# A change to a kernel

A Trainium2 kernel in raw Bass. Each change is traced through the code before it is run; then its result is given, and at the end why.

## The inputs

The reference program's inputs, by name, type and shape:

~~~text
L0_attn_x: float32 [8, 512, 128]
L0_attn_qkv_w: float32 [384, 128]
L0_attn_qkv_b: float32 [384]
L0_attn_proj_w: float32 [128, 128]
L0_attn_proj_b: float32 [128]
L0_ffn_Wqkv: float32 [6, 128, 3072]
L0_ffn_q_scale: float32 [6, 64]
L0_ffn_k_scale: float32 [6, 64]
L0_ffn_Wo: float32 [6, 1024, 128]
L0_ffn_ln_g: float32 [6, 128]
L0_ffn_ln_b: float32 [6, 128]
L0_ffn_W1: float32 [6, 128, 682]
L0_ffn_b1: float32 [6, 682]
L0_ffn_W2: float32 [6, 341, 128]
L0_ffn_b2: float32 [6, 128]
~~~

## The kernel

This version passes the check below. Parts that the changes do not touch are left out, as marked.

~~~python
import numpy as np
import concourse.bass as bass
from concourse import mybir
from contextlib import ExitStack
F32 = mybir.dt.float32
BF16 = mybir.dt.bfloat16
ALU = mybir.AluOpType
ACT = mybir.ActivationFunctionType
AX = mybir.AxisListType
D = 128
B = 8
S = 512
T = S // 128
HEADS = 16
LAYERS = 6
HD = D // HEADS
A_SCALE = 1.0 / float(np.sqrt(HD))
ROWS = 64
WD = 64
INNER = HEADS * WD
WIN = 32
# ... lines 22 to 25 left out
FF = 341
FC = [128, 128, FF - 256]
EPS = 1e-5
NVEC = 9
def flat(ap):
    return ap.rearrange("p a b -> p (a b)")
def program(nc, xT, a_wT, a_b, a_pT, a_pb, a_rope, win_rope, masks, ident_in,
            wqkv, wo, w1, w2, vecs, qk_scale, outT):
    ctx = ExitStack()
    with ctx:
        def sem(name):
            return ctx.enter_context(nc.semaphore(name))
# ... lines 38 to 41 left out
        x1 = sb(ctx, "x1", [128, B, S])
        xres = sb(ctx, "xres", [128, B + 1, S])
        xn = sb(ctx, "xn", [128, B, S])
        ident = sb(ctx, "ident", [128, 128])
# ... lines 46 to 68 left out
        def alone(engine):
            engine.sem_inc(waited, 1)
        def ln_copy(act, src, b0, shift):
            for k in range(2):
                if shift:
                    act.activation(ln_x[0:64, k, :], src[0:64, b0 + k, :], ACT.Copy)
                    act.activation(ln_x[64:128, k, 1:S], src[64:128, b0 + k, 0:S - 1], ACT.Copy).then_inc(ln_x_ready, 1)
                else:
                    act.activation(ln_x[:, k, :], src[:, b0 + k, :], ACT.Copy).then_inc(ln_x_ready, 1)
# ... lines 78 to 100 left out
        def ln_finish(dve, dst, b0, v, gain=None, bias=None):
# ... lines 102 to 107 left out
            if gain is not None:
                for k in range(2):
                    dve.wait_ge(ln_n_ready, v + k + 1 - 2 * B)
                    dve.tensor_scalar(dst[:, b0 + k, :], ln_n[:, k, :], gain, bias, ALU.mult, ALU.add).then_inc(ln_done, 1)
            dve.wait_ge(ln_done, v + 2)
            alone(dve)
# ... lines 114 to 125 left out
        part = ExitStack()
# ... lines 127 to 129 left out
        w_proj_a = sb(part, "w_proj_a", [128, D])
        bias_proj = sb(part, "bias_proj", [128, 1])
# ... lines 132 to 134 left out
        rot_a = sb(part, "rot_a", [128, T, 2 * D])
        rot_b = sb(part, "rot_b", [128, T, 2 * D])
        rest = sb(part, "rest", [128, T, 2 * D])
        qk_st = sb(part, "qk_st", [128, 2, T * HEADS, ROWS], BF16)
        qkT = sb(part, "qkT", [128, 2, 2, HEADS // 2, S], BF16)
        v_a = sb(part, "v_a", [128, 2, T, HEADS, 32])
# ... lines 141 to 143 left out
        mx_T = sb(part, "mx_T", [24, S], BF16)
        pT_a = [sb(part, f"pT_a{k}", [128, 4, S - 128 * k]) for k in range(T)]
        o_a = sb(part, "o_a", [128, 2, S])
        rs_a = sb(part, "rs_a", [128, T, 4])
        ao_t = sb(part, "ao_t", [128, T, D])
        ao_a = sb(part, "ao_a", [128, S])
        s1_psum = ps(part, "s1_psum", [128, 2, S])
        s2_psum = ps(part, "s2_psum", [128, 2, S])
        o_psum = ps(part, "o_psum", [128, 2, S])
        tr_psum = ps(part, "tr_psum", [128, 2, S], BF16)
        m_psum = ps(part, "m_psum", [128, S])
# ... lines 155 to 158 left out
        a_v = sem("a_v")
        a_rota = sem("a_rota")
        a_rotb = sem("a_rotb")
        a_rope_done = sem("a_rope_done")
# ... lines 163 to 168 stand in the diff
        s1_done = sem("s1_done")
        max_done = sem("max_done")
        mx_step = sem("mx_step")
        mt_in = sem("mt_in")
        s2_done = sem("s2_done")
        p_ready = sem("p_ready")
        pv_a = sem("pv_a")
        o_read = sem("o_read")
        ot_a = sem("ot_a")
        rs_ready = sem("rs_ready")
        ao_ready = sem("ao_ready")
        aot_done = sem("aot_done")
        aot_read = sem("aot_read")
        a_out = sem("a_out")
        a_done = sem("a_done")
        UNITS1 = [(0, [0, 1, 2, 3])] + [(1, [0, 1]), (1, [2, 3])] + [(j, [e]) for j in (2, 3) for e in range(4)]
        UNITS2 = [(k, [e]) for k in (0, 1) for e in range(4)] + [(2, [0, 1]), (2, [2, 3])] + [(3, [0, 1, 2, 3])]
        NQ = len(UNITS1)
        NU = 4 * NQ
        LAST = {3: 0, 7: 1, 9: 2, 10: 3}
        def unit(units, p):
            quad = p // NQ
            return (quad // 2, (quad + (units is UNITS2)) % 2) + units[p % NQ]
        Q_PARTS = (slice(0, 3), slice(4, 6), slice(3, 4))
        K_PARTS = (slice(2, 5), slice(1, 6, 4), slice(0, 1))
        MROW = 6 * HD
        def st_part(i, n):
            return qk_st[:, i, :, 0:MROW].rearrange("p t (r d) -> p t r d", d=HD)[:, :, (Q_PARTS, K_PARTS)[i][n], :]
        def by_head(tile, i):
            return tile[:, :, :].rearrange("p j (h d) -> p j h d", d=HD)[:, :, HEADS * i:HEADS * i + HEADS, :]
        def spread(ap, reps):
            return ap.unsqueeze(3).broadcast_to([128, T, HEADS, reps, HD])
        def places(ap):
            return ap.rearrange("p (j h) r d -> p j h r d", h=HEADS)
        def since(engine, semaphore, value):
# ... lines 204 to 222 stand in the diff
                sp.dma_start(x1[:, :, :], xT).then_inc(x_in, 16)
                sp.dma_start(ident[:, :], ident_in).then_inc(const_in, 16)
                sp.dma_start(mask_f[:, :], masks).then_inc(const_in, 16)
                sp.dma_start(w_qkv_a[:, :], a_wT).then_inc(const_in, 16)
                sp.dma_start(bias_a[:, :], a_b.partition_broadcast(128)).then_inc(const_in, 16)
# ... lines 228 to 241 stand in the diff
                pool.memset(mean_w[:, :], 1.0 / D).then_inc(const_ready, 1)
                pool.memset(eps_col[:, :], EPS).then_inc(const_ready, 1)
                pool.memset(v_a[:, :, :, :, :], 1.0).then_inc(const_ready, 1)
                pool.memset(qk_st[:, 0, :, :], 0.0).then_inc(const_ready, 1)
                pool.memset(qk_st[:, 1, :, :], -1.0).then_inc(const_ready, 1)
                pool.wait_ge(const_in, 7 * 16)
# ... lines 248 to 254 stand in the diff
                        pool.tensor_copy(v_a[:, 1 - parity, :, :, 0:HD],
                                         qkv_a[:, :, 2 * D:3 * D].rearrange("p j (h d) -> p j h d", d=HD)).then_inc(a_v, 1)
                    if prep:
                        s = t + 2
                        half = HD // 2
                        qk = qkv_a[:, :, 0:2 * D].rearrange("p j (h d) -> p j h d", d=HD)
                        ra = rot_a[:, :, :].rearrange("p j (h d) -> p j h d", d=HD)
                        rb = rot_b[:, :, :].rearrange("p j (h d) -> p j h d", d=HD)
                        def table(i, lo, hi):
                            return rope_a[:, :, i, lo:hi].unsqueeze(2).broadcast_to([128, T, 2 * HEADS, hi - lo])
                        pool.wait_ge(a_qkv, 4 * s + 4)
                        since(pool, parts_ready, 2 * s)
                        alone(pool)
                        pool.tensor_tensor(ra, qk, table(0, 0, HD), ALU.mult).then_inc(a_rota, 1)
                        pool.tensor_tensor(rb[:, :, :, 0:half], qk[:, :, :, half:HD], table(1, half, HD), ALU.mult).then_inc(a_rotb, 1)
                        pool.tensor_tensor(rb[:, :, :, half:HD], qk[:, :, :, 0:half], table(1, 0, half), ALU.mult).then_inc(a_rotb, 1)
                        pool.wait_ge(a_rota, s + 1)
# ... lines 272 to 278 stand in the diff
                            pool.tensor_tensor(by_head(rest, i), by_head(rot_a, i),
                                               places(st_part(i, 0))[:, :, :, 0, :], ALU.subtract).then_inc(rest_ready, 1)
                        pool.wait_ge(rest_ready, 2 * s + 2)
# ... lines 282 to 289 stand in the diff
                                               places(st_part(i, 1))[:, :, :, 0, :], ALU.subtract).then_inc(parts_ready, 1)
                slots(pool, slot)
            @block.scalar
            def _(act):
                act.wait_ge(x_in, 16)
                act.wait_ge(const_ready, 7)
                with act.Fori(0, B // 2) as pair:
# ... lines 297 to 357 stand in the diff
                    b0 = pair * 2
                    ln_scalar(act, x1, b0, b0 + B, ln_bank)
            @block.tensor
            def _(pe):
                pe.wait_ge(const_in, 7 * 16)
                pe.wait_ge(const_ready, 7)
                with pe.Fori(0, B // 2) as pair:
# ... lines 365 to 395 stand in the diff
                        if one:
                            for i, e in enumerate(es1):
                                ins = nc.tensor.matmul(s1_psum[:, p % 2, w1 * i + w1 - 128:w1 * i + w1], ident_bf[:, :],
                                                       mask_bf[:, 0:128], start=False, stop=e == es1[-1])
                            ins.then_inc(s1_done, 1)
                        if two:
                            for i, e in enumerate(es2):
# ... lines 403 to 420 stand in the diff
                        pe.wait_ge(o_read, 4 * t + quad + 3)
                        if quad == 0 and prep:
                            pe.wait_ge(a_qkv, 4 * (t + 3))
                        elif quad == 0:
                            pe.wait_ge(a_done, t + 1)
                        else:
                            pe.wait_ge(ao_ready, 4 * t + quad + 4)
                        alone(pe)
                        for j in range(T):
                            ins = nc.tensor.transpose(m_psum[:, 128 * j:128 * j + 128], o_a[:, quad % 2, 128 * j:128 * j + 128],
                                                      ident[:, :])
                        ins.then_inc(ot_a, 1)
                    def fill(at, n, g):
                        since(pe, tr_read, fills + at)
                        alone(pe)
                        pr = 4 * g + 2 * (n % 2)
                        for c in range(2):
                            for j in range(T):
                                r = HEADS * j + 2 * (pr + c)
                                ins = nc.tensor.transpose(tr_psum[:, c, 128 * j:128 * j + 128],
# ... lines 441 to 448 stand in the diff
                        ins.then_inc(tr_done, 1)
                    def project(j):
                        if j == 0:
                            pe.wait_ge(a_x, t + 3)
                            since(pe, a_done, t + 1)
                        else:
                            pe.wait_ge(a_qkv, 4 * (t + 2) + j)
# ... lines 456 to 500 stand in the diff
                    b0 = pair * 2
                    ln_tensor(pe, b0 + B, ln_bank)
            @block.vector
            def _(dve):
# ... lines 505 to 507 left out
                with dve.Fori(0, B // 2) as pair:
                    b0 = pair * 2
                    ln_vector(dve, xn, b0, b0, ln_bank)
                dve.sem_inc(a_done, 1)
                dve.sem_inc(ao_ready, 4)
                dve.sem_inc(o_read, 2)
# ... lines 514 to 536 stand in the diff
                        if step % 2 == 0:
                            src = m if step == 0 else rest4
                            ins = dve.tensor_copy(parts[:, :, :, step // 2, :], src)
                        else:
                            src = m if step == 1 else rest4
                            ins = dve.tensor_tensor(rest4, src, parts[:, :, :, step // 2, :], ALU.subtract)
                        ins.then_inc(mx_step, 1)
                    def normalise(quad):
                        g, par = quad // 2, (quad + 1) % 2
                        dve.wait_ge(ot_a, 4 * t + quad + 3)
                        dve.wait_ge(ao_ready, 4 * t + quad + 4)
                        alone(dve)
                        o = m_psum[:, :].rearrange("p (j e d) -> p j e d", j=T, e=4)
                        dve.reciprocal(rs_a[:, :, :], o[:, :, :, HD]).then_inc(rs_ready, 1)
                        dve.wait_ge(rs_ready, 4 * t + quad + 1)
                        alone(dve)
# ... lines 553 to 582 stand in the diff
                    ln_vector(dve, xres, b0, b0 + B, ln_bank)
        part.close()
        part = ExitStack()
# ... lines 586 to 662 left out
        HW = HALF * WD
# ... lines 664 to 673 left out
        def stream(engine, l, step):
            for st in range(STEPS):
                step(HEAD, 0, l * B, st)
            with engine.Fori(1, B) as b:
                for st in range(STEPS):
                    step(BODY, b, l * B + b, st)
            for st in range(LAG):
                step(TAIL, B, l * B + B, st)
        with nc.Block() as block:
            @block.sync
            def _(sp):
                sp.dma_start(rope_base[:, :, :], win_rope).then_inc(base_in, 16)
                with sp.Fori(0, LAYERS) as l:
                    sp.wait_ge(attn_done, l * (B * T) + 1)
                    sp.dma_start(w_qkv[:, :], wqkv[l, :, :]).then_inc(attn_w_in, 16)
                    sp.dma_start(w_o[:, :, :], wo[l, :, :, :]).then_inc(attn_w_in, 16)
                    sp.dma_start(scale_bc[:, :], qk_scale[l, :].partition_broadcast(128)).then_inc(attn_w_in, 16)
                    sp.wait_ge(ffn_done, l * B + B)
                    sp.dma_start(vec[:, :], vecs[l, :, :]).then_inc(ffn_w_in, 16)
                    sp.dma_start(w_1[:, :], w1[l, :, :]).then_inc(ffn_w_in, 16)
                    sp.dma_start(w_2[:, :, :], w2[l, :, :, :]).then_inc(ffn_w_in, 16)
                with sp.Fori(0, B) as b:
                    sp.wait_ge(fin, b + 1)
                    sp.dma_start(outT[:, b, :], x1[:, b, :]).then_inc(out_done, 16)
                sp.wait_ge(out_done, 16 * B)
            @block.gpsimd
            def _(pool):
# ... lines 701 to 707 left out
                with pool.Fori(0, LAYERS) as l:
# ... lines 709 to 711 left out
                    with pool.Fori(0, B) as b:
                        base = (l * B + b) * STEPS
                        for i in range(STEPS):
# ... lines 715 to 717 left out
                            pool.tensor_tensor(flat(rots[:, k, :, :]), flat(rota[:, k, :, :]), flat(rotb[:, k, :, :]),
                                               ALU.add).then_inc(rots_ready, 1)
                            pool.wait_ge(ss_ready, n + 1)
                            alone(pool)
# ... lines 722 to 725 left out
            def _(act):
# ... lines 727 to 729 left out
                def copy_proj(base, i, q):
                    act.wait_ge(proj_done, 4 * (base + i) + q + 1)
                    dst = raw[:, i % 2, q, :] if q < 2 else flat(v_t[:, i % 4, 2 * q - 4:2 * q - 2, :])
                    act.activation(dst, pj_psum[:, q % 2, :], ACT.Copy).then_inc(proj_read, 1)
                def squares(base, i):
                    n = base + i
                    act.wait_ge(proj_read, 4 * n + 4)
                    act.activation(flat(sq[:, i % 2, :, :]), flat(raw[:, i % 2, :, :]), ACT.Square).then_inc(sq_ready, 1)
                def copy_t(base, i, q):
# ... lines 739 to 741 left out
                    act.activation(dst, t_psum[:, :].rearrange("p (c t) -> p c t", c=4), ACT.Copy).then_inc(t_read, 1)
                def exponentials(base, i):
                    act.wait_ge(sub_ready, base + i + 1)
                    act.activation(flat(pe_[:, i % 2, :, :]), flat(pr[:, i % 2, :, :]), ACT.Exp).then_inc(exp_ready, 1)
                def copy_pt(base, i):
                    act.wait_ge(pt_done, base + i + 1)
                    act.activation(pT[:, i % 2, :], t_psum[:, :], ACT.Copy).then_inc(pt_read, 1)
                def copy_ot(base, i):
                    act.wait_ge(ot_done, base + i + 1)
                    act.activation(flat(oT[:, i % 2, :, :]), ow_psum[:, :], ACT.Copy).then_inc(ot_read, 1)
                def copy_xs(b, j):
                    to = WIN + 128 * j
                    lo = 0 if j else 1
                    act.activation(xs[0:64, to:to + 128], xres[0:64, b, 128 * j:128 * j + 128], ACT.Copy)
                    act.activation(xs[64:128, to + lo:to + 128], xres[64:128, b, 128 * j + lo - 1:128 * j + 127],
                                   ACT.Copy).then_inc(xs_ready, 1)
                def step(mode, b, u, st):
                    def run(stage, lag, *more):
                        if runs(mode, st, lag):
                            _, v, i = place(b, u, st, lag)
# ... lines 762 to 803 left out
            def _(pe):
                pe.wait_ge(pad_zero, 5)
                pe.wait_ge(ln_done, 2 * B)
                def proj(base, i, q):
# ... lines 808 to 810 left out
                    if q < 2:
                        at = WIN + 128 * j
                        ins = nc.tensor.matmul(pj_psum[:, q, :], xs[:, at:at + 128], w_qkv[:, col:col + HW],
                                               start=True, stop=True)
                    else:
                        for w in (2 * q - 4, 2 * q - 3):
                            at = 128 * j + WIN * w
                            for par in range(2):
                                cols = w_qkv[:, col:col + HW].rearrange("p (c r d) -> p r c d", r=2, d=WD)[:, par, :, :]
                                to = 256 * (w % 2)
                                ins = nc.tensor.matmul(pj_psum[64 * par:64 * par + 64, q % 2, to:to + 256],
                                                       xs[:, at:at + 64], cols, start=True, stop=True)
                    ins.then_inc(proj_done, 1)
                def t_qk(base, i, q):
# ... lines 825 to 829 left out
                    for c in range(4):
                        ins = nc.tensor.transpose(t_psum[:, 128 * c:128 * c + 128],
                                                  qkn[:, i % 2, q, 128 * c:128 * c + 128], ident[:, :])
                    ins.then_inc(t_done, 1)
                def scores(base, i):
                    j, g = i // 2, i % 2
                    pe.wait_ge(t_read, 2 * (base + i) + 2)
                    first = 128 + (0 if j == 0 else 256)
                    for par in range(2):
                        nc.tensor.matmul(s_psum[:, par, 0:256], ident_bf[:, :], mask_bf[:, first:first + 256],
                                         start=True, stop=False)
                    for par in range(2):
                        r = slice(64 * par, 64 * par + 64)
                        for c in range(4):
                            for w in range(4):
                                ins = nc.tensor.matmul(s_psum[32 * w:32 * w + 32, par, 64 * c:64 * c + 64],
                                                       qT[r, i % 2, c, 32 * w:32 * w + 32],
                                                       kT[r, 4 * g + c, 128 * j + 32 * w:128 * j + 32 * w + 64],
                                                       start=False, stop=c == 3)
                    ins.then_inc(s_done, 1)
                def t_p(base, i):
                    pe.wait_ge(exp_ready, base + i + 1)
                    for c in range(4):
                        ins = nc.tensor.transpose(t_psum[:, 128 * c:128 * c + 128],
                                                  flat(pe_[:, i % 2, 2 * c:2 * c + 2, :]), ident[:, :])
                    ins.then_inc(pt_done, 1)
                def values(base, i, par):
                    n = base + i
                    pe.wait_ge(pt_read, n + 1)
                    pe.wait_ge(proj_read, 4 * n + 6)
                    alone(pe)
                    r = slice(64 * par, 64 * par + 64)
                    for c in range(4):
                        for w in range(4):
                            ins = nc.tensor.matmul(ov_psum[32 * w:32 * w + 32, par, 64 * c:64 * c + 64],
                                                   pT[r, i % 2, 128 * c + 32 * w:128 * c + 32 * w + 32],
                                                   v_t[r, i % 4, w, 64 * c:64 * c + 64], start=True, stop=True)
                    if par:
                        ins.then_inc(pv_done, 1)
# ... lines 869 to 1066 left out
    scale = base[None, :] ** ((t - f(S // 2)) / f(WIN // 2))[:, None]
    c, s = np.cos(ang), np.sin(ang)
    rows = []
# ... lines 1070 to 1112 left out
~~~

## The check

Each version is built for the chip and then run in the instruction-level simulator with its race detector on. The run must end, and the outputs must be finite and agree with the reference within bounds. A version can fail by a data race, a semaphore race, a deadlock, NaN or inf, wrong values, a read of memory that it has not written, or a refusal by the build. The simulator fills memory that was never written with NaN and refuses most reads of bytes that still belong to an earlier tile.

## Change 1, to the kernel above

~~~diff
--- before.py
+++ after.py
@@ -163,6 +163,7 @@
         part1_ready = sem("part1_ready")
         rest_ready = sem("rest_ready")
         part2_ready = sem("part2_ready")
+        part2_again = sem("part2_again")
         parts_ready = sem("parts_ready")
         tr_done = sem("tr_done")
         tr_read = sem("tr_read")
@@ -204,19 +205,29 @@
             if not (isinstance(value, int) and value < 1):
                 engine.wait_ge(semaphore, value)
         def fills_before(t):
-            return 0 if isinstance(t, int) and t < -1 else 10 * t + 14
+            if isinstance(t, int) and t < 0:
+                return (0, 4)[t + 2]
+            if isinstance(t, int) and t == B - 1:
+                return 10 * t + 9
+            return 10 * t + 13
         def slots(engine, slot):
-            slot(-2, 0, True, False, False)
-            slot(-1, 1, True, True, False)
+            slot(-2, 0, (True, False, False), (True, False))
+            slot(-1, 1, (True, True, False), (True, True))
             with engine.Fori(0, B // 2 - 1) as pair:
-                slot(pair * 2, 0, True, True, True)
-                slot(pair * 2 + 1, 1, True, True, True)
-            slot(B - 2, 0, False, True, True)
-            slot(B - 1, 1, False, False, True)
-        FILL_AT = (1, 3, 5, 7)
-        PROJ_AT = (2, 4, 6, 8)
+                slot(pair * 2, 0, (True, True, True), (True, True))
+                slot(pair * 2 + 1, 1, (True, True, True), (True, True))
+            slot(B - 2, 0, (False, True, True), (False, True))
+            slot(B - 1, 1, (False, False, True), (False, False))
+        HEAD_UNITS = 13
+        PROJ_AT = (13, 14, 16, 17)
+        LAST_MAXIMA_AT = 13
+        FILL_AT = (14, 16, 18, 20)
         MAXIMA_AT = NU // 2 + 7
-        PART1_AT = 20
+        PART1_AT = 26
+        PART2_AT = 33
+        LAST_FILL_AT = (37, 39, 41, 43)
+        OUT_AT = 7
+        OUT_T_AT, PROJ_OUT_AT = NU + 9, NU + 11
         with nc.Block() as block:
             @block.sync
             def _(sp):
@@ -228,14 +239,18 @@
                 sp.dma_start(w_proj_a[:, :], a_pT).then_inc(const_in, 16)
                 sp.dma_start(bias_proj[:, :], a_pb).then_inc(const_in, 16)
                 sp.dma_start(rope_a[:, :, :, :], a_rope).then_inc(const_in, 16)
-                def slot(t, parity, prep, one, two):
+                def slot(t, parity, now, after):
+                    _, one, two = now
+                    def place_maxima(at, buf, g):
+                        sp.wait_ge(tr_read, fills_before(t) + at + 1)
+                        for par in range(2):
+                            r = ROWS * par + MROW
+                            sp.dma_start(qkT[r:r + 3, buf, 0, 4 * g:4 * g + 4, :],
+                                         mx_T[12 * par:12 * par + 12, :]).then_inc(mt_in, 16)
+                    if two:
+                        place_maxima(0, parity, 1)
                     if one:
-                        for g in range(2):
-                            sp.wait_ge(tr_read, fills_before(t) + (5, 9 if prep else 6)[g])
-                            for par in range(2):
-                                r = 64 * par + MROW
-                                sp.dma_start(qkT[r:r + 3, 1 - parity, 0, 4 * g:4 * g + 4, :],
-                                             mx_T[12 * par:12 * par + 12, :]).then_inc(mt_in, 16)
+                        place_maxima(two + 4, 1 - parity, 0)
                 slots(sp, slot)
             @block.gpsimd
             def _(pool):
@@ -248,7 +263,8 @@
                 pool.tensor_copy(ident_bf[:, :], ident[:, :]).then_inc(const_ready, 1)
                 pool.tensor_copy(mask_bf[:, :], mask_f[:, :]).then_inc(const_ready, 1)
                 pool.wait_ge(const_ready, 7)
-                def slot(t, parity, prep, one, two):
+                def slot(t, parity, now, after):
+                    prep, one, two = now
                     if one:
                         pool.wait_ge(ao_ready, 4 * t + 4)
                         alone(pool)
@@ -272,7 +288,7 @@
                         pool.wait_ge(a_rotb, 2 * s + 2)
                         alone(pool)
                         pool.tensor_tensor(rot_a[:, :, :], rot_a[:, :, :], rot_b[:, :, :], ALU.add).then_inc(a_rope_done, 1)
-                        pool.wait_ge(part1_ready, 2 * s + 2)
+                        pool.wait_ge(part1_ready, 6 * s + 2)
                         pool.wait_ge(a_rope_done, s + 1)
                         alone(pool)
                         for i in range(2):
@@ -282,8 +298,7 @@
                         alone(pool)
                         for i in range(2):
                             pool.tensor_copy(places(st_part(i, 1))[:, :, :, 0, :], by_head(rest, i)).then_inc(part2_ready, 1)
-                            pool.tensor_copy(places(st_part(i, 1))[:, :, :, 1, :], by_head(rest, i)).then_inc(part2_ready, 1)
-                        pool.wait_ge(part2_ready, 4 * s + 4)
+                        pool.wait_ge(part2_ready, 2 * s + 2)
                         alone(pool)
                         for i in range(2):
                             pool.tensor_tensor(places(st_part(i, 2))[:, :, :, 0, :], by_head(rest, i),
@@ -297,61 +312,69 @@
                     b0 = pair * 2
                     ln_scalar(act, x1, b0, b0, ln_bank)
                 act.wait_ge(ln_done, B)
-                def slot(t, parity, prep, one, two):
+                def slot(t, parity, now, after):
+                    prep, one, two = now
                     fills = fills_before(t)
-                    late = 5 * one
                     def read_fill(at, n, buf, g):
                         act.wait_ge(tr_done, fills + at + 1)
                         pr = 4 * g + 2 * (n % 2)
                         act.activation(qkT[:, buf, n // 2, pr:pr + 2, :], tr_psum[:, :, :], ACT.Copy).then_inc(tr_read, 1)
-                    def read_maxima(g):
-                        act.wait_ge(tr_done, fills + (5, 9 if prep else 6)[g])
-                        since(act, mt_in, 32 * (2 * t + 2 + g))
+                    def read_maxima(at, before):
+                        act.wait_ge(tr_done, fills + at + 1)
+                        since(act, mt_in, 32 * before)
                         act.activation(mx_T[:, :], tr_psum[0:24, 0, :], ACT.Copy).then_inc(tr_read, 1)
-                    def read_output(quad):
-                        act.wait_ge(pv_a, 16 * t + 4 * quad + 8)
-                        act.wait_ge(ot_a, 4 * t + quad + 1)
+                    def read_output(u, quad):
+                        act.wait_ge(pv_a, 16 * t + 16 * u + 4 * quad + 8)
+                        act.wait_ge(ot_a, 4 * t + 4 * u + quad + 1)
                         alone(act)
                         act.activation(o_a[:, quad % 2, :], o_psum[:, quad % 2, :], ACT.Copy).then_inc(o_read, 1)
+                    def exponentials(u, p):
+                        _, _, k, es = unit(UNITS2, p)
+                        n, w, quad = len(es), 128 * (T - k), p // NQ
+                        act.wait_ge(s2_done, t * NU + (u * NU + p + 1))
+                        act.wait_ge(pv_a, 16 * t + (16 * u + 4 * quad + k + 1))
+                        alone(act)
+                        act.activation(flat(pT_a[k][:, es[0]:es[0] + n, :]), s2_psum[:, p % 2, 0:n * w], ACT.Exp,
+                                       scale=A_SCALE).then_inc(p_ready, 1)
+                    def first_parts(i, r):
+                        if i == 0 and r == 0:
+                            act.wait_ge(a_rope_done, t + 3)
+                            alone(act)
+                        act.activation(places(st_part(i, 0))[:, :, :, r, :], by_head(rot_a, i), ACT.Copy).then_inc(part1_ready, 1)
                     if prep:
                         since(act, a_proj, 4 * (t + 2))
                         alone(act)
                         act.activation(xa[:, :], xn[:, t + 2, :], ACT.Copy).then_inc(a_x, 1)
-                    for p in range(NU):
-                        if two:
-                            _, _, k, es = unit(UNITS2, p)
-                            n, w, quad = len(es), 128 * (T - k), p // NQ
-                            if quad and p % NQ == 2:
-                                read_output(quad - 1)
-                            act.wait_ge(s2_done, t * NU + p + 1)
-                            act.wait_ge(pv_a, 16 * t + 4 * quad + k + 1)
+                    for P in range(HEAD_UNITS, NU + HEAD_UNITS):
+                        u, p = P // NU, P % NU
+                        if two and P == LAST_MAXIMA_AT:
+                            read_maxima(0, 2 * t + 1)
+                        if one and P - 1 in FILL_AT:
+                            n = FILL_AT.index(P - 1)
+                            read_fill(two + n, n, 1 - parity, 1)
+                        if one and P == MAXIMA_AT + 1:
+                            read_maxima(two + 4, 2 * t + 2)
+                        if prep and P - 1 in LAST_FILL_AT:
+                            n = LAST_FILL_AT.index(P - 1)
+                            read_fill(two + 5 * one + n, n, parity, 0)
+                        if (two, after[1])[u]:
+                            exponentials(u, p)
+                        if P % NQ == 1 and (two, after[1])[P // NQ // 5]:
+                            read_output(P // NQ // 5, (P // NQ - 1) % 4)
+                        if prep and PART1_AT <= P < PART1_AT + 4:
+                            r = P - PART1_AT - 1
+                            if P == PART1_AT:
+                                first_parts(0, 0)
+                                first_parts(1, 0)
+                            elif r < 2:
+                                first_parts(r, 1)
+                            else:
+                                first_parts(0, 2)
+                                first_parts(1, 2)
+                        if two and P == OUT_T_AT + 1:
+                            act.wait_ge(aot_done, t + 1)
                             alone(act)
-                            act.activation(flat(pT_a[k][:, es[0]:es[0] + n, :]), s2_psum[:, p % 2, 0:n * w], ACT.Exp,
-                                           scale=A_SCALE).then_inc(p_ready, 1)
-                        if one and p - 1 in FILL_AT:
-                            n = FILL_AT.index(p - 1)
-                            read_fill(n, n, 1 - parity, 1)
-                        if one and p == MAXIMA_AT + 1:
-                            read_maxima(0)
-                        if prep and p == PART1_AT:
-                            act.wait_ge(a_rope_done, t + 3)
-                            alone(act)
-                            for i in range(2):
-                                for r in range(3):
-                                    ins = act.activation(places(st_part(i, 0))[:, :, :, r, :], by_head(rot_a, i), ACT.Copy)
-                                ins.then_inc(part1_ready, 1)
-                    if prep:
-                        for n in range(3):
-                            read_fill(late + n, n, parity, 0)
-                    if one:
-                        read_maxima(1)
-                    if two:
-                        read_output(3)
-                    if prep:
-                        read_fill(late + 3 + one, 3, parity, 0)
-                    if two:
-                        act.wait_ge(aot_done, t + 1)
-                        act.activation(ao_a[:, :], m_psum[:, :], ACT.Copy).then_inc(aot_read, 1)
+                            act.activation(ao_a[:, :], m_psum[:, :], ACT.Copy).then_inc(aot_read, 1)
                 slots(act, slot)
                 act.wait_ge(a_done, B + 1)
                 with act.Fori(0, B // 2) as pair:
@@ -365,31 +388,34 @@
                     b0 = pair * 2
                     ln_tensor(pe, b0, ln_bank)
                 pe.wait_ge(ln_done, B)
-                def slot(t, parity, prep, one, two):
-                    fills, late = fills_before(t), 5 * one
+                def slot(t, parity, now, after):
+                    prep, one, two = now
+                    fills = fills_before(t)
                     def rows(par):
                         return slice(ROWS * par, ROWS * par + ROWS)
-                    def scores(p):
+                    def scores(u, p):
+                        one, two = (now[1:], after)[u]
+                        par = (parity + u) % 2
                         if one:
                             g1, par1, j, es1 = unit(UNITS1, p)
                             w1 = 128 * (j + 1)
                             if p % (2 * NQ) == 0:
-                                since(pe, tr_read, fills + 4 * g1)
-                            since(pe, max_done, t * NU + (NU + p - 1))
+                                since(pe, tr_read, fills + (two + 4 if g1 else slot_fills))
+                            since(pe, max_done, t * NU + (u * NU + NU + p - 1))
                         if two:
                             g2, par2, k, es2 = unit(UNITS2, p)
                             w2 = 128 * (T - k)
                             if p % (2 * NQ) == 0:
-                                pe.wait_ge(mt_in, 32 * (2 * t + g2 + 1))
-                            pe.wait_ge(p_ready, t * NU + p + 1)
+                                pe.wait_ge(mt_in, 64 * t + (64 * u + 32 * g2 + 32))
+                            pe.wait_ge(p_ready, t * NU + (u * NU + p + 1))
                         alone(pe)
                         if one:
-                            q, k_ = (qkT[rows(par1), 1 - parity, i, :, :] for i in range(2))
+                            q, k_ = (qkT[rows(par1), 1 - par, i, :, :] for i in range(2))
                             for i, e in enumerate(es1):
                                 nc.tensor.matmul(s1_psum[:, p % 2, w1 * i:w1 * i + w1], q[:, 4 * g1 + e, 128 * j:128 * j + 128],
                                                  k_[:, 4 * g1 + e, 0:w1], start=i == 0, stop=False)
                         if two:
-                            q, k_ = (qkT[rows(par2), parity, i, :, :] for i in range(2))
+                            q, k_ = (qkT[rows(par2), par, i, :, :] for i in range(2))
                             for i, e in enumerate(es2):
                                 nc.tensor.matmul(s2_psum[:, p % 2, w2 * i:w2 * i + w2], k_[:, 4 * g2 + e, 128 * k:128 * k + 128],
                                                  q[:, 4 * g2 + e, 128 * k:S], start=i == 0, stop=False)
@@ -403,18 +429,18 @@
                                 ins = nc.tensor.matmul(s2_psum[:, p % 2, w2 * i:w2 * i + 128], mask_bf[:, 0:128],
                                                        ident_bf[:, :], start=False, stop=e == es2[-1])
                             ins.then_inc(s2_done, 1)
-                    def values(last):
+                    def values(u, last):
                         quad, k = last // NQ, LAST[last % NQ]
                         g, par = quad // 2, (quad + 1) % 2
                         if quad == 0 and k == 0:
-                            pe.wait_ge(a_v, t + 1)
+                            pe.wait_ge(a_v, t + (u + 1))
                         if k == 0:
-                            pe.wait_ge(o_read, 4 * t + quad + 1)
-                        pe.wait_ge(p_ready, t * NU + last + 3)
+                            pe.wait_ge(o_read, 4 * t + (4 * u + quad + 1))
+                        pe.wait_ge(p_ready, t * NU + (u * NU + last + 3))
                         alone(pe)
                         for e in range(4):
                             ins = nc.tensor.matmul(o_psum[32 * e:32 * e + 32, quad % 2, 128 * k:S],
-                                                   v_a[:, parity, k, 8 * g + 2 * e + par, :], pT_a[k][:, e, :],
+                                                   v_a[:, (parity + u) % 2, k, 8 * g + 2 * e + par, :], pT_a[k][:, e, :],
                                                    start=k == 0, stop=k == T - 1)
                         ins.then_inc(pv_a, 1)
                     def output(quad):
@@ -441,8 +467,8 @@
                                                           qk_st[:, n // 2, r:r + 2, :], ident_bf[:, :])
                         ins.then_inc(tr_done, 1)
                     def transpose_maxima(g):
-                        since(pe, tr_read, fills + (4, 8 if prep else 5)[g])
-                        pe.wait_ge(mx_step, 5 * (2 * t + g + 3))
+                        since(pe, tr_read, fills + (0 if g else two + 4))
+                        pe.wait_ge(mx_step, 10 * t + (10 if g else 15))
                         alone(pe)
                         for j in range(T):
                             ins = nc.tensor.transpose(tr_psum[0:24, 0, 128 * j:128 * j + 128], mx_st[:, j, :], ident_bf[:, :])
@@ -456,45 +482,42 @@
                         alone(pe)
                         nc.tensor.matmul(m_psum[:, 0:3 * D], xa[:, 128 * j:128 * j + 128], w_qkv_a[:, :],
                                          start=True, stop=True).then_inc(a_proj, 1)
-                    for p in range(NU):
-                        if one or two:
-                            scores(p)
-                        if two and p >= 2 and (p - 2) % NQ in LAST:
-                            values(p - 2)
-                        if two and p >= NQ and p % NQ == 4:
-                            output(p // NQ - 1)
-                        if one and p in FILL_AT:
-                            fill(FILL_AT.index(p), FILL_AT.index(p), 1)
-                        if prep and p in PROJ_AT:
-                            project(PROJ_AT.index(p))
-                        if one and p == MAXIMA_AT:
+                    slot_fills = two + 5 * one + 4 * prep
+                    for P in range(HEAD_UNITS, NU + HEAD_UNITS):
+                        u, p = P // NU, P % NU
+                        if any((now[1:], after)[u]):
+                            scores(u, p)
+                        v, last = (P - 2) // NU, (P - 2) % NU
+                        if (two, after[1])[v] and last % NQ in LAST:
+                            values(v, last)
+                        if prep and P in PROJ_AT:
+                            project(PROJ_AT.index(P))
+                        if two and P >= NQ + OUT_AT and P % NQ == OUT_AT:
+                            output(P // NQ - 1)
+                        if two and P == LAST_MAXIMA_AT:
+                            transpose_maxima(1)
+                        if one and P in FILL_AT:
+                            n = FILL_AT.index(P)
+                            fill(two + n, n, 1)
+                        if one and P == MAXIMA_AT:
                             transpose_maxima(0)
-                    if prep:
-                        pe.wait_ge(parts_ready, 2 * (t + 3))
-                        fill(late + 0, 0, 0)
-                    if two:
-                        values(NU - 2)
-                    if prep:
-                        fill(late + 1, 1, 0)
-                    if two:
-                        values(NU - 1)
-                    if prep:
-                        fill(late + 2, 2, 0)
-                    if one:
-                        transpose_maxima(1)
-                    if two:
-                        output(3)
-                    if prep:
-                        fill(late + 3 + one, 3, 0)
-                    if two:
-                        pe.wait_ge(ao_ready, 4 * t + 8)
-                        alone(pe)
-                        for j in range(T):
-                            ins = nc.tensor.transpose(m_psum[:, 128 * j:128 * j + 128], ao_t[:, j, :], ident[:, :])
-                        ins.then_inc(aot_done, 1)
-                        pe.wait_ge(aot_read, t + 1)
-                        alone(pe)
-                        nc.tensor.matmul(m_psum[:, :], w_proj_a[:, :], ao_a[:, :], start=True, stop=True).then_inc(a_out, 1)
+                        if prep and P in LAST_FILL_AT:
+                            n = LAST_FILL_AT.index(P)
+                            if n == 0:
+                                pe.wait_ge(parts_ready, 2 * t + 6)
+                                pe.wait_ge(part1_ready, 6 * t + 18)
+                                pe.wait_ge(part2_again, 2 * t + 6)
+                            fill(two + 5 * one + n, n, 0)
+                        if two and P == OUT_T_AT:
+                            pe.wait_ge(ao_ready, 4 * t + 8)
+                            alone(pe)
+                            for j in range(T):
+                                ins = nc.tensor.transpose(m_psum[:, 128 * j:128 * j + 128], ao_t[:, j, :], ident[:, :])
+                            ins.then_inc(aot_done, 1)
+                        if two and P == PROJ_OUT_AT:
+                            pe.wait_ge(aot_read, t + 1)
+                            alone(pe)
+                            nc.tensor.matmul(m_psum[:, :], w_proj_a[:, :], ao_a[:, :], start=True, stop=True).then_inc(a_out, 1)
                 slots(pe, slot)
                 pe.wait_ge(a_done, B + 1)
                 with pe.Fori(0, B // 2) as pair:
@@ -514,23 +537,31 @@
                 dve.sem_inc(ot_a, 2)
                 dve.sem_inc(p_ready, 2)
                 dve.sem_inc(pv_a, 4)
-                def slot(t, parity, prep, one, two):
-                    def maximum(p):
+                def slot(t, parity, now, after):
+                    prep, one, two = now
+                    def maximum(u, p):
                         g, par, j, es = unit(UNITS1, p)
                         n, w = len(es), 128 * (j + 1)
-                        dve.wait_ge(s1_done, t * NU + (NU + p + 1))
+                        dve.wait_ge(s1_done, t * NU + (u * NU + NU + p + 1))
+                        if p % (2 * NQ) == 0:
+                            since(dve, mx_step, 10 * t + (10 * u + 5 * g + 5))
                         alone(dve)
                         at = 4 * par + es[0]
                         dve.tensor_reduce(mx_a[:, g, j, at:at + n], s1_psum[:, p % 2, 0:n * w].rearrange("p (e w) -> p e w", w=w),
                                           AX.X, ALU.max).then_inc(max_done, 1)
-                    def split_maxima(g, step):
-                        n = 2 * t + 2 + g
+                    def split_maxima(u, g, step):
+                        n = 2 * t + 2 * u + g
                         m = mx_a[:, g, :, :].rearrange("p j (a e) -> p j a e", e=4)
                         rest4 = mx_rest[:, :, :].rearrange("p j (a e) -> p j a e", e=4)
                         parts = mx_st[:, :, :].rearrange("p j (a c e) -> p j a c e", a=2, c=3)
                         if step == 0:
-                            since(dve, tr_done, fills_before(t) + (-1, 5)[g])
-                            dve.wait_ge(max_done, (t + 1) * NU + 2 * NQ * (g + 1))
+                            if g == 0:
+                                since(dve, tr_done, fills_before(t) + two)
+                            elif not (isinstance(t, int) and t == -1):
+                                dve.wait_ge(tr_done, fills_before(t) + two + 4 * one + 1)
+                            else:
+                                dve.wait_ge(tr_done, fills_before(t) + 5)
+                            dve.wait_ge(max_done, t * NU + (u * NU + 2 * NQ * (g + 1)))
                         else:
                             dve.wait_ge(mx_step, 5 * n + step)
                         alone(dve)
@@ -553,30 +584,34 @@
                         dst = ao_t[:, :, 64 * g:64 * g + 64].rearrange("p j (e a d) -> p j e a d", a=2, d=HD)[:, :, :, par, :]
                         dve.tensor_tensor(dst, o[:, :, :, 0:HD], rs_a[:, :, :].unsqueeze(3).broadcast_to([128, T, 4, HD]),
                                           ALU.mult).then_inc(ao_ready, 1)
-                    since(dve, mx_step, 5 * (2 * t + 2))
-                    for p in range(NU):
-                        if two and p >= NQ and p % NQ == 5:
-                            normalise(p // NQ - 1)
-                        if one:
-                            maximum(p)
-                            if 0 <= p - 2 * NQ < 5:
-                                split_maxima(0, p - 2 * NQ)
-                        if prep and p - 1 in PROJ_AT:
-                            j = PROJ_AT.index(p - 1)
+                    for P in range(HEAD_UNITS, NU + HEAD_UNITS):
+                        u, p = P // NU, P % NU
+                        if two and P > NQ + OUT_AT and P % NQ == OUT_AT + 1:
+                            normalise(P // NQ - 1)
+                        if (one, after[0])[u]:
+                            maximum(u, p)
+                        if after[1] and 0 <= P - NU - 1 < 5:
+                            split_maxima(1, 1, P - NU - 1)
+                        if one and 0 <= P - 2 * NQ < 5:
+                            split_maxima(1, 0, P - 2 * NQ)
+                        if prep and P in PROJ_AT:
+                            j = PROJ_AT.index(P)
                             if j == 0:
                                 since(dve, a_v, t + 2)
                             dve.wait_ge(a_proj, 4 * (t + 2) + j + 1)
                             alone(dve)
                             dve.tensor_tensor(qkv_a[:, j, :], m_psum[:, 0:3 * D], bias_a[:, :], ALU.add).then_inc(a_qkv, 1)
-                    if one:
-                        for step in range(5):
-                            split_maxima(1, step)
-                    if two:
-                        normalise(3)
-                        dve.wait_ge(a_out, t + 1)
-                        alone(dve)
-                        dve.scalar_tensor_tensor(x1[:, t, :], m_psum[:, :], bias_proj[:, :], x1[:, t, :],
-                                                 ALU.add, ALU.add).then_inc(a_done, 1)
+                        if prep and P == PART2_AT:
+                            dve.wait_ge(part2_ready, 2 * t + 6)
+                            alone(dve)
+                            for i in range(2):
+                                part = places(st_part(i, 1))
+                                dve.tensor_copy(part[:, :, :, 1, :], part[:, :, :, 0, :]).then_inc(part2_again, 1)
+                        if two and P == PROJ_OUT_AT:
+                            dve.wait_ge(a_out, t + 1)
+                            alone(dve)
+                            dve.scalar_tensor_tensor(x1[:, t, :], m_psum[:, :], bias_proj[:, :], x1[:, t, :],
+                                                     ALU.add, ALU.add).then_inc(a_done, 1)
                 slots(dve, slot)
                 with dve.Fori(0, B // 2) as pair:
                     b0 = pair * 2
~~~

### Trace

1. The hunks in order.
 a. New semaphore `part2_again`.
 b. `fills_before`, `slots` and the position constants: each slot now gets `now` and `after`, and runs units P = 13..56.
 c. SP: `place_maxima` (tr_read, mt_in, qkT, mx_T).
 d. Pool: waits `part1_ready, 6 * s + 2` and `part2_ready, 2 * s + 2`; the second copy of part 1 is removed.
 e. ACT: exponentials, fills, maxima, outputs and first parts are re-placed (pT_a, qkT, mx_T, o_a, qk_st, ao_a).
 f. PE: scores, values, fills, maxima, projections and outputs are re-placed (s1, s2, o, tr, m PSUM).
 g. DVE: maxima, splits and normalisation are re-placed; new bf16 copies in qk_st.

2. Constants. NQ = 1+2+8 = 11, NU = 44. P 13..43 is u=0, p 13..43; P 44..56 is u=1, p 0..12. The next slot starts at p 13, so units are contiguous for each batch. Slot -2 has `after=(True, False)` and starts s1 of batch 0. Slot -1 finishes it and, by `after[1]`, starts s2 of batch 0. Slot 6 has `after=(False, True)`, slot 7 none.

3. Fill counts. Slot -2: 4. Slot -1: 5+4 = 9, total 13 = `fills_before(0)`. A full slot is 1+5+4 = 10. Slot 6 starts at 73 and makes 1+5 = 6, giving 79 = 10·7+9. Slot 7 makes one. PE order is maxima(1) at 13, fills at 14/16/18/20, maxima(0) at 29, last fills at 37/39/41/43. This agrees with indices 0, `two + n`, `two + 4` and `two + 5 * one + n`. ACT reads them in that order at 13, 15..21, 30, 38..44. Each PE fill waits `since(pe, tr_read, fills + at)`, so tr_psum is read before it is rewritten.

4. s1 chain. Slot -2, P=44: `since(pe, max_done, ...)` is -88+44+44-1 = -1, skipped; tr_read is waited to 0+`slot_fills` = 4, the g=0 fills. Maximum waits s1_done 1. In slot -1, p=13 waits s1_done 14 and p=22 waits tr_read 4+0+4 = 8, the four g=1 fills. Does the local `two` in `scores` spoil that number when u=1? There p is at most 12, so g1=0 and `slot_fills` is used. Closed.

5. Maxima splitting. Slot t does n=2t+2 at P 22..26 and n=2t+3 at P 45..49. Slot -1 gives n=0 waiting max_done 22 and n=1 waiting 44. The first rewrite of mx_a by the next batch at p=0 waits mx_step 10t+15, all of n=2t+2; at p=22 it waits 10t+10, all of n=2t+1. mx_st: step 0 of g=0 waits tr_done `fills_before(t) + two` (maxima(1) transposed); g=1 waits `two + 4 * one + 1` more, index `two + 4` done; for slot -1 it is 4+5 = 9, also right. PE waits mx_step 10t+10 and 10t+15; slot 7 waits 80 = 16·5. The last split, n=15, is in slot 6 under `after[1]`. Closed.

6. mx_T and DMA. Placements are: slot -1 one, then two per full slot. ACT waits 32·(2t+1) before maxima(1) and 32·(2t+2) before maxima(0). PE waits `64 * t + (64 * u + 32 * g2 + 32)`: slot -1, u=1 gives 32; slot 0, p=22 gives 64; slot 0, u=1 gives 96. Can a later placement's increments meet an earlier wait? The Trainium skill's DMA page warns that two DMAs in flight on one semaphore can do that. The two of a pair are waited for together, and the next pair waits for tr_read, which ACT posts only after the previous 32 arrived. Closed.

7. qkT reuse. g=1 fills in slot t write buffer `1 - parity` for batch t+1; its former user, batch t-1, had its last s2 at P=43 of slot t-1. The last fills write buffer `parity`, g=0, for batch t+2; batch t's g=0 s2 ended at P=21, and g=1 still reads other head indices. The tr_done increment comes from PE work issued after those reads, and the Trainium skill's TensorE page says matmuls complete in program order. SP's maxima rows are written only after every s1 maximum of that group.

8. s2, pT_a, o_psum. p_ready starts at 2: scores p waits p+1 (p-2 read), values waits last+3. pv_a starts at 4: exponentials wait 4·quad+k+1, exactly the previous quad's same k. Slot -1, u=1, p=0 gives s2_done 1 and pv_a 1. Values at P use last = P-2: 11..54, again contiguous. `a_v, t + (u + 1)` in slot -1, u=1 is 1; Pool's slot -1 copy posts it into v_a[0], and PE reads `(parity + u) % 2` = 0.
 ACT reads outputs at P=56 (quad 0 of the next batch), 23, 34, 45 (quads 1, 2, 3). With `P // NQ // 5` these are u=1,0,0,0. Waits ot_a 4t+4u+quad+1 cover the former use of o_a. PE outputs at 18, 29, 40, 51 come later; DVE normalises at 19, 30, 41, 52.

9. m_psum. project(0) waits a_done t+1, the former batch's final add; output(0) waits a_qkv 4(t+3) or a_done; quads 1..3 wait ao_ready; `OUT_T_AT` = 53 waits 4t+8; 55 waits aot_read. Slot -1's project(0) skips a_done: does anything order it after slot -2's j=3 addition? PE waited parts_ready 2, which Pool posts after a_qkv 4. Closed.

10. qk_st and the split copies. ACT posts six part1 increments in the order (0,0),(1,0),(0,1),(1,1),(0,2),(1,2), so 6s+2 means both place-0 parts, the only ones Pool reads. Is rot_a rewritten in the next slot while ACT still reads it for places 1 and 2? PE waits `part1_ready, 6 * t + 18` before the last fills; Pool's next rope waits a_qkv, which follows PE's later projections. Ordered. DVE waits part2_ready 2t+6 before copying place 0 to place 1; place 1 exists for both (slice 4:6 and indices 1, 5). PE waits `part2_again, 2 * t + 6`, two increments per batch from s=0. Pool's later rewriting of place 0 follows part1_ready, which follows ACT's tr_done reads of fills after that wait. Both operands are bf16 SBUF views with the same partitions, legal for VectorE. Old qk_st reads by g=1 fills end before ACT's P=21 read, ahead of P=26.

11. Deadlock. DVE P=33 needs Pool, which needs ACT P=26, which needs a_rope_done, which needs DVE P=17: all earlier. PE 37 needs DVE 33. DVE P=13 needs a_v t+2, which Pool posts after ao_ready 4t+4, posted at P=52 of the previous slot. PE 44 needs ACT's read at the top of P=44, before its exponential. PE 55 needs ACT 54, which follows PE 53; DVE 55 needs PE 55. In slot 7, a_done reaches 9, as the tail waits want. No cycle.

12. Left over: one extra semaphore; the Trainium skill gives 256 per core, and the declarations left out do not permit a total. `fills_before(t) + two` adds a bool to a loop expression, numerically one.

13. No fault was met. The riskiest access is ACT's split first parts with rot_a and qk_st released early; PE's waits on part1_ready, part2_again and parts_ready before the last fills close it. The forecast is a pass, with residual risk in the many re-based counts.

Verdict before the run: it passes the check (chance of passing: 84 in 100).

### Result

The version passed the check.

## Why change 1 passed

A near version deadlocked:

~~~text
DeadlockException: Deadlock detected!
simulate(): machine quiescent with 6 timeline(s) still parked — deadlock:
  Core 0: PE waits for ACT, ACT waits for PE.
  The program has branches, so an instruction said to be still to come may never run.
  Core 0: PE is stuck at I-2332 (RegisterAlu, just before kernel.py:456): o_read (Sem134) is 2 and must be >= 3. ACT I-547 (Activation, kernel.py:330) would add 1, but comes 24 instructions after I-497, where ACT is stuck; 15 more instructions would add to it.
[cut]
~~~

From that version to this one:

~~~diff
--- before.py
+++ after.py
@@ -360,6 +360,6 @@
                         if (two, after[1])[u]:
                             exponentials(u, p)
-                        if two and P >= NQ + 1 and P % NQ == 1:
-                            read_output(0, P // NQ - 1)
+                        if P % NQ == 1 and (two, after[1])[P // NQ // 5]:
+                            read_output(P // NQ // 5, (P // NQ - 1) % 4)
                         if prep and PART1_AT <= P < PART1_AT + 4:
                             r = P - PART1_AT - 1
~~~

The fragile place is the software-pipelined output read. Each slot starts at unit 13, so with `P % NQ == 1` quad 0 of a batch is read at P=56 of the slot before. `P % NQ == 1` holds at P = 23, 34, 45 and 56. The corrected call gives (u, quad) = (0,1), (0,2), (0,3), (1,0), and `(two, after[1])[P // NQ // 5]` guards the last with the next slot's flag.

The near version guarded all four with `two`, which is False in slot -1. Batch 0's quad 0 was never copied to o_a, and `o_read` stayed at the initial 2 from `dve.sem_inc(o_read, 2)`. In slot 0 at P=18, `output(0)` waits 4·0+0+3 = 3, which is the message's "must be >= 3". ACT's next read comes at P=23, likely I-547. ACT is likely stuck at P=19 on the fill that PE issues at P=18 after `output(0)`. So each waits for the other.

In full slots the old arguments (0, 4) gave the same waits and bank as (1, 0). In slot 7 the old guard would also have read at P=56, waiting pv_a 136 where only 4+128 = 132 are posted (not run); `after[1]` False prevents that too.

The rule comes from the code's counts and the message.

On a chip. No chip run of this version is shown, and a pass in the simulator leaves that open.

The trace in hindsight. The forecast was right. Step 8 decided it: it places the reads at 56, 23, 34 and 45 with u = 1, 0, 0, 0. It did not test the guard in slots -1 and 7, nor quote `output`'s wait on `o_read`; step 11's cycle search omits that edge too. Step 13 names the first parts as riskiest, whereas the printed failure lay in the output reads. The pass settles the open doubt in step 12 over the unseen semaphore count; that step rested on left-out declarations.

To carry over. When a loop is rotated so that a slot begins work for the next batch, check that every producer and consumer of that early work takes the next batch's guard. Count the semaphore through the first and last slots.
